# A change to a kernel

A Trainium2 kernel in Tile for eight cores. Each change is traced through the code before it is run; then its result is given, and at the end why.

## The inputs

From the reference program:

~~~python
kernel_name = 'mk_audio_tower_d1_tok_audfeat1024_r4_93ba7c'
~~~

The reference program's inputs, by name, type and shape, before any split over the cores:

~~~text
x: bfloat16 [32, 375, 256]
L0_tok_conv_w: bfloat16 [256, 256, 2]
L0_tok_conv_b: bfloat16 [256]
L0_tok_ln_gamma: bfloat16 [256]
L0_tok_ln_beta: bfloat16 [256]
L0_attn_W_q: bfloat16 [256, 256]
L0_attn_W_k: bfloat16 [256, 256]
L0_attn_W_v: bfloat16 [256, 256]
L0_attn_W_o: bfloat16 [256, 256]
L0_attn_W_down_kv: bfloat16 [256, 64]
L0_attn_W_up_k: bfloat16 [64, 256]
L0_attn_W_up_v: bfloat16 [64, 256]
L0_ffn_gate_w: bfloat16 [16, 256]
L0_ffn_Wg: bfloat16 [16, 1024, 256]
L0_ffn_Wu: bfloat16 [16, 1024, 256]
L0_ffn_Wd: bfloat16 [16, 256, 1024]
L0_ffn_Sg: bfloat16 [512, 256]
L0_ffn_Su: bfloat16 [512, 256]
L0_ffn_Sd: bfloat16 [256, 512]
~~~

## The kernel

This version passes the check below. Parts that the changes do not touch are left out, as marked.

~~~python
from concourse import mybir
import concourse.bass as bass
from concourse.masks import make_identity
from concourse.kernels.custom_comms.mesh import tile_mesh_einops_device
BF = mybir.dt.bfloat16
F16 = mybir.dt.float16
F32 = mybir.dt.float32
I32 = mybir.dt.int32
AF = mybir.ActivationFunctionType
AL = mybir.AluOpType
AX = mybir.AxisListType
SH = ("core_a", "core_b", "hbm")
G8 = [list(range(8))]
NB, T, D = 4, 188, 256
N = NB * T
CAP = 752
TS = [128] * 5 + [112]
EPS = 1e-5
ROW = 288
ITERS = 11
def input_shard_spec():
    return {
        "x": (SH, None, None),
        "L0_ffn_Wg": (SH, None, None),
        "L0_ffn_Wu": (SH, None, None),
        "L0_ffn_Wd": (SH, None, None),
    }
def kernel(tc, ins, outs):
# ... lines 29 to 31 left out
    PE, V, S, P = nc.tensor, nc.vector, nc.scalar, nc.gpsimd
    x = ins["x"]
    table = nc.dram_tensor("tok_table", [8 * 768, ROW // 2], I32)
    dense = nc.dram_tensor("dense_eo", [8 * 768, D], BF)
    fin = nc.dram_tensor("fin_all", [8 * 768, D], BF)
    with tc.sbuf_pool(name="cst", bufs=1) as cst, tc.sbuf_pool(name="wts", bufs=1) as wts:
        S.preload_act_table_set("natural_log_exp_and_others")
        identf = cst.tile([128, 128], F32, name="identf")
        make_identity(nc, identf[:])
        ident = cst.tile([128, 128], BF, name="ident")
        V.tensor_copy(ident[:], identf[:])
        halfI = cst.tile([128, 128], BF, name="halfI")
        V.tensor_scalar(halfI[:], identf[:], 0.5, None, AL.mult)
        ones1 = cst.tile([1, 128], BF, name="ones1")
        V.memset(ones1[:], 1.0)
        epsT = cst.tile([128, 1], F32, name="epsT")
        V.memset(epsT[:], EPS)
        def load_nat(name, src, a, w, eng):
            t = wts.tile([128, a, w], BF, name=name)
            eng.dma_start(out=t[:], in_=src.rearrange("(a p) w -> p a w", p=128))
            return t
        h2 = cst.tile([128, 6, D], F32, name="h2")
        xtab_i = cst.tile([128, 6, ROW // 2], I32, name="xtab")
        P.memset(xtab_i[:, 5, :], 0)
        xtab = xtab_i[:].bitcast(BF)
        xnT = cst.tile([128, 2, 768], BF, name="xnT")
        h2T = cst.tile([128, 2, 768], F32, name="h2T")
        rs2 = cst.tile([128, 6], F32, name="rs2")
        gwT = cst.tile([128, 2, 16], F32, name="gwT")
        scw = cst.tile([128, 94], F32, name="scw")
        bones = cst.tile([128, 128], BF, name="bones")
        tri = cst.tile([128, 128], BF, name="tri")
# ... lines 64 to 66 left out
        P.affine_select(out=tri[:], in_=bones[:], pattern=[[1, 128]], compare_op=AL.is_gt, fill=0.0, base=0, channel_multiplier=-1)
        iot = cst.tile([128, 768], F16, name="iot")
        P.iota(iot[:], pattern=[[1, 768]], base=0, channel_multiplier=0, allow_small_or_imprecise_dtypes=True)
        sval = cst.tile([128, 6], F32, name="sval")
        P.iota(sval[:], pattern=[[128, 6]], base=0, channel_multiplier=1, allow_small_or_imprecise_dtypes=True)
        ones94 = cst.tile([128, 94], BF, name="ones94")
        P.memset(ones94[:], 1.0)
        kv = cst.tile([128, 3], F32, name="kv")
        P.iota(kv[:], pattern=[[1, 3]], base=1, channel_multiplier=0, allow_small_or_imprecise_dtypes=True)
        rc_i = cst.tile([128, 3], I32, name="rc_i")
# ... lines 77 to 79 left out
        with tc.sbuf_pool(name="pa", bufs=1) as pa, tc.sbuf_pool(name="pw", bufs=3) as pw, \
                tc.psum_pool(name="psA", bufs=1) as ps:
            def sm_():
                return ps.tile([128, 512], F32, name="s", bufs=4)
            def mm():
                return ps.tile([128, 512], F32, name="m", bufs=3)
            def mb():
                return ps.tile([128, 1024], BF, name="m", bufs=3)
            def om():
                return ps.tile([128, 512], F32, name="o", bufs=1)
            cw = pa.tile([128, 2, 512], BF, name="cw")
            nc.sync.dma_start(out=cw[:], in_=ins["L0_tok_conv_w"].rearrange("(a p) i k -> p a (i k)", p=128))
            vec3 = pa.tile([1, 3, 256], BF, name="vec3")
            for i, nme in enumerate(("L0_tok_conv_b", "L0_tok_ln_gamma", "L0_tok_ln_beta")):
                P.dma_start(out=vec3[:, i, :], in_=ins[nme].rearrange("(p f) -> p f", p=1))
            xt = pa.tile([128, 6, 512], BF, name="xt")
# ... lines 96 to 121 left out
            wup = wts.tile([64, 2, 256], BF, name="wup")
# ... lines 123 to 126 left out
            gw = wts.tile([16, 256], BF, name="gw")
# ... lines 128 to 136 left out
            wc = pa.tile([128, 4, 256], BF, name="wc")
# ... lines 138 to 148 left out
            gb = pa.tile([128, 512], F32, name="gb")
# ... lines 150 to 152 left out
            xT = pa.tile([128, 6, 4, 128], BF, name="xT")
            for t in range(6):
                n = TS[t]
                pt = ps.tile([128, 1024], BF, name="s", bufs=4)
# ... lines 157 to 163 left out
            wkv = pa.tile([128, 2, 256], BF, name="wkv")
            P.tensor_tensor(wkv[:], wk[:], wv[:], AL.add)
            wkvT = pa.tile([128, 2, 256], BF, name="wkvT")
# ... lines 167 to 172 left out
            wlT = pa.tile([64, 256], BF, name="wlT")
# ... lines 174 to 177 left out
            wqp = pa.tile([128, 2, 4, 4, 32], BF, name="wqp")
            wkp = pa.tile([128, 2, 4, 4, 32], BF, name="wkp")
            P.memset(wqp[:], 0.0)
            P.memset(wkp[:], 0.0)
            wvp = pa.tile([128, 2, 256], BF, name="wvp")
# ... lines 183 to 189 left out
            gwf = pa.tile([16, 256], F32, name="gwf")
            gsum = pa.tile([16, 1], F32, name="gsum")
            V.tensor_scalar(gwf[:], gw[:], 1.0, None, AL.mult, AL.add, accum_out=gsum[:])
            gm = pa.tile([16, 1], F32, name="gm")
# ... lines 194 to 199 left out
            dec = pa.tile([128, 2, T], F32, name="dec")
# ... lines 201 to 208 left out
            onesk = pa.tile([128, 2], F32, name="onesk")
# ... lines 210 to 214 left out
            zT = pa.tile([128, 2, NB, 192], BF, name="zT")
            P.memset(zT[:, :, :, 188:192], 0.0)
            VA = []
            for b in range(NB):
                va = pa.tile([128, 16, 17], BF, name=f"va{b}")
                vb = pa.tile([128, 8, 2, 17], BF, name=f"vb{b}")
                P.memset(va[:, :, 16:17], 1.0)
                P.memset(vb[:], 0.0)
                for hf in range(2):
                    r = slice(64 * hf, 64 * hf + 64)
                    P.tensor_copy(vb[r, :, hf, 16:17], onesk[r, 1:2].unsqueeze(1).broadcast_to([64, 8, 1]))
                VA.append((va, vb))
            rcall = pa.tile([128, NB, 2, 2, 8], F32, name="rcall")
            P.memset(rcall[:], 1.0)
            lgp = pa.tile([128, 6, 16], F32, name="lgp")
            P.memset(lgp[:, 5, :], 0.0)
            fac = pa.tile([128, 192], BF, name="fac")
            facf = pa.tile([128, 192], F32, name="facf")
            P.iota(facf[:], pattern=[[1, 192]], base=-128, channel_multiplier=0, allow_small_or_imprecise_dtypes=True)
            S.activation(facf[:], facf[:], AF.Abs)
            S.activation(fac[:], facf[:], AF.Exp, scale=-0.01)
            h = pa.tile([128, 6, D], F32, name="h")
            z = pa.tile([128, 6, D], BF, name="z")
            def stats(src, n, rs):
                st = pw.tile([128, 6], F32, name="st", bufs=6)
                ag = pw.tile([128, 2], F32, name="ag", bufs=6)
                lv = pw.tile([128, 1], F32, name="lv", bufs=6)
                V.bn_stats(st[0:n], src)
                V.bn_aggr(ag[0:n], st[0:n])
                S.activation(lv[0:n], ag[0:n, 1:2], AF.Ln, bias=epsT[0:n])
                S.activation(rs, lv[0:n], AF.Exp, scale=-0.5)
                return ag
            rsT = pa.tile([128, 2, 6], F32, name="rsT")
            def tok_conv(t, pc):
                n = TS[t]
                PE.matmul(pc[0:n, 0:256], lhsT=ones1[:, 0:n], rhs=vec3[:, 0, :], start=True, stop=False, skip_group_check=True)
                for kt in range(4):
                    ih = kt % 2
                    PE.matmul(pc[0:n, 0:256], lhsT=xT[:, t, kt, 0:n], rhs=wc[:, kt, :], start=False, stop=False, skip_group_check=True)
                    PE.matmul(pc[0:n, ih * 128:ih * 128 + 128], lhsT=xT[:, t, kt, 0:n], rhs=halfI[:], start=False, stop=(kt == 3), skip_group_check=True)
            def tok_z(t):
                n = TS[t]
                pz = mb()
                for i in range(2):
                    PE.transpose(pz[:, i * 128:i * 128 + n], z[0:n, t, i * 128:i * 128 + 128], ident[0:n, 0:n])
                g = t * 128
                while g < t * 128 + n:
                    b = g // T
                    e = min(t * 128 + n, (b + 1) * T)
                    S.copy(zT[:, :, b, g - b * T:e - b * T],
                           pz[:, 0:256].rearrange("p (i c) -> p i c", i=2)[:, :, g - t * 128:e - t * 128])
                    g = e
            def tok(*grp):
                pcs, ags = {}, {}
                for t in grp:
                    pcs[t] = sm_()[:, 0:256]
                    tok_conv(t, pcs[t])
                for t in grp:
                    ags[t] = stats(pcs[t][0:TS[t]], TS[t], rsT[0:TS[t], 0, t:t + 1])
                for t in grp:
                    n = TS[t]
                    V.scalar_tensor_tensor(h[0:n, t, :], pcs[t][0:n], ags[t][0:n, 0:1], gb[0:n, 0:256], AL.subtract, AL.mult)
                for t in grp:
                    n = TS[t]
                    V.scalar_tensor_tensor(h[0:n, t, :], h[0:n, t, :], rsT[0:n, 0, t:t + 1], gb[0:n, 256:512], AL.mult, AL.add)
                for t in grp:
                    ags[t] = stats(h[0:TS[t], t, :], TS[t], rsT[0:TS[t], 1, t:t + 1])
                for t in grp:
                    n = TS[t]
                    V.tensor_scalar(z[0:n, t, :], h[0:n, t, :], ags[t][0:n, 0:1], rsT[0:n, 1, t:t + 1], AL.subtract, AL.mult)
                for t in grp:
                    tok_z(t)
            zero = cst.tile([128, 1536], BF, name="zero")
            P.tensor_scalar(zero[:], xT[:, 0:3, :, :].rearrange("p a b c -> p (a b c)"), 0.0, None, AL.mult)
            for i in range(8):
                nc.sync.dma_start(
                    out=dense[i * 768:(i + 1) * 768, :].rearrange("(p a) d -> p (a d)", p=128),
                    in_=zero[:],
                )
            oT = pa.tile([128, 2, N], BF, name="oT")
            QT, KT, Q2, K2 = [], [], [], []
            def qkv(b):
                qt = pa.tile([128, 4, T], BF, name=f"qt{b}")
                kt_ = pa.tile([128, 4, 192], BF, name=f"kt{b}")
                q2 = pa.tile([128, 4, T], BF, name=f"q2{b}")
                k2 = pa.tile([128, 4, 192], BF, name=f"k2{b}")
                va, vb = VA[b]
                QT.append(qt)
                KT.append(kt_)
                Q2.append(q2)
                K2.append(k2)
                for gp in range(2):
                    gs = slice(gp * 2, gp * 2 + 2)
                    pq, pk = mm(), mm()
                    for gi in range(2):
                        g = gp * 2 + gi
                        for i in range(2):
                            PE.matmul(pq[:, gi * T:(gi + 1) * T], lhsT=wqp[:, i, g, :, :].rearrange("p j d -> p (j d)"), rhs=zT[:, i, b, 0:T], start=(i == 0), stop=(i == 1))
                    for gi in range(2):
                        g = gp * 2 + gi
                        for i in range(2):
                            PE.matmul(pk[:, gi * 192:(gi + 1) * 192], lhsT=wkp[:, i, g, :, :].rearrange("p j d -> p (j d)"), rhs=zT[:, i, b, :], start=(i == 0), stop=(i == 1))
                    S.copy(qt[:, gs, :].rearrange("p a b -> p (a b)"), pq[:, 0:2 * T])
                    V.tensor_copy(kt_[:, gs, :].rearrange("p a b -> p (a b)"), pk[:, 0:384])
                    P.tensor_tensor(q2[:, gs, :], qt[:, gs, :], fac[:, 0:T].unsqueeze(1).broadcast_to([128, 2, T]), AL.mult)
                    P.tensor_tensor(k2[:, gs, :], kt_[:, gs, :], fac[:].unsqueeze(1).broadcast_to([128, 2, 192]), AL.mult)
                pv = mm()
                for i in range(2):
                    PE.matmul(pv[:, 0:256], lhsT=zT[:, i, b, 0:128], rhs=wvp[:, i, :], start=(i == 0), stop=(i == 1))
                for hf in range(2):
                    for i in range(2):
                        PE.matmul(pv[64 * hf:64 * hf + 64, 256:512], lhsT=zT[:, i, b, 128:192], rhs=wvp[:, i, :], start=(i == 0), stop=(i == 1), skip_group_check=True)
                S.copy(va[:, :, 0:16], pv[:, 0:256].rearrange("p (h d) -> p h d", h=16))
                for hf in range(2):
                    r = slice(64 * hf, 64 * hf + 64)
                    (V.tensor_copy if hf else S.copy)(vb[r, :, hf, 0:16], pv[r, 256:512].rearrange("p (m f d) -> p m f d", m=8, f=2)[:, :, hf, :])
            def scores(b, hh):
                qt, kt_, q2, k2 = QT[b], KT[b], Q2[b], K2[b]
                Pt = []
                for u in range(3):
                    su_ = [sm_(), sm_()]
                    for gi in range(2):
                        g = hh * 2 + gi
                        c = gi * T
                        if u < 2:
                            for (kk, qq, q0, q1) in ((kt_, qt, 0, 128), (k2, q2, 128, T)):
                                for bank in range(2):
                                    r = slice(32 * (u * 2 + bank), 32 * (u * 2 + bank) + 16)
                                    PE.matmul(su_[bank][:, c + q0:c + q1], lhsT=kk[r, g, 0:128], rhs=qq[r, g, q0:q1], start=True, stop=True, skip_group_check=True)
                        else:
                            for (kk, qq, q0, q1) in ((k2, q2, 0, 128), (kt_, qt, 128, T)):
                                for bank in range(2):
                                    for hf in range(2):
                                        r = slice(32 * (bank * 2 + hf), 32 * (bank * 2 + hf) + 16)
                                        PE.matmul(su_[bank][64 * hf:64 * hf + 64, c + q0:c + q1], lhsT=kk[r, g, 128:192], rhs=qq[r, g, q0:q1], start=True, stop=True, skip_group_check=True)
                    q0, q1 = (0, 128) if u < 2 else (128, T)
                    pe_ = pw.tile([128, 4, T], BF, name=f"pp{u}")
                    for bank in range(2):
                        sv = su_[bank][:, 0:2 * T].rearrange("p (b q) -> p b q", b=2)[:, :, q0:q1]
                        V.tensor_tensor(sv, sv, dec[:, u // 2, q0:q1].unsqueeze(1).broadcast_to([128, 2, q1 - q0]), AL.mult)
                        S.activation(pe_[:, 2 * bank:2 * bank + 2, :].rearrange("p a q -> p (a q)"), su_[bank][:, 0:2 * T], AF.Exp, scale=1.0 / 16)
                    Pt.append(pe_)
                return Pt
            def pv_out(b, hh, Pt):
                va, vb = VA[b]
                o = om()
                for gi in range(2):
                    g = hh * 2 + gi
                    for m in range(2):
                        for (qi, q0, q1) in ((0, 0, 128), (1, 128, T)):
                            n = q1 - q0
                            c0 = qi * 136 + (gi * 4 + 2 * m) * 17
                            PE.matmul(o[0:n, c0:c0 + 34], lhsT=Pt[2][:, m * 2 + gi, q0:q1], rhs=vb[:, g * 2 + m, :, :].rearrange("p f d -> p (f d)"), start=True, stop=False, skip_group_check=True)
                            for f in range(2):
                                PE.matmul(o[0:n, c0 + 17 * f:c0 + 17 * f + 17], lhsT=Pt[m][:, f * 2 + gi, q0:q1], rhs=va[:, g * 4 + 2 * m + f, :], start=False, stop=True, skip_group_check=True)
                on = pw.tile([128, 2, 128], BF, name="on")
                pt = mb()
                for (qi, n) in ((0, 128), (1, 60)):
                    ov = o[0:n, qi * 136:qi * 136 + 136].rearrange("p (h d) -> p h d", d=17)
                    rc = rcall[0:n, b, hh, qi, :]
                    V.reciprocal(rc, ov[:, :, 16])
                    V.tensor_tensor(on[0:n, qi, :].rearrange("p (h d) -> p h d", d=16), ov[:, :, 0:16],
                                    rc.unsqueeze(2).broadcast_to([n, 8, 16]), AL.mult)
                    PE.transpose(pt[:, qi * 128:qi * 128 + n], on[0:n, qi, :], ident[0:n, 0:n])
                S.copy(oT[:, hh, b * T:(b + 1) * T], pt[:, 0:T])
            agp = {}
            def post_a(t):
                n = TS[t]
                pw_ = mm()
                for i in range(2):
                    PE.matmul(pw_[0:n, 0:256], lhsT=oT[:, i, t * 128:t * 128 + n], rhs=wo[:, i, :], start=(i == 0), stop=(i == 1))
                V.tensor_tensor(h2[0:n, t, :], pw_[0:n, 0:256], h[0:n, t, :], AL.add)
                agp[t] = stats(h2[0:n, t, :], n, rs2[0:n, t:t + 1])
            def post_b(t):
                n = TS[t]
                ph = mm()
                for i in range(2):
                    PE.transpose(ph[:, i * 128:i * 128 + n], h2[0:n, t, i * 128:i * 128 + 128], identf[0:n, 0:n])
                S.copy(h2T[:, :, t * 128:t * 128 + n], ph[:, 0:256].rearrange("p (i c) -> p i c", i=2)[:, :, 0:n])
                for i in range(2):
                    PE.matmul(ph[0:n, 256:272], lhsT=h2T[:, i, t * 128:t * 128 + n], rhs=gwT[:, i, :], start=(i == 0), stop=(i == 1))
                V.tensor_scalar(lgp[0:n, t, :], ph[0:n, 256:272], rs2[0:n, t:t + 1], None, AL.mult)
                V.tensor_scalar(xtab[0:n, t, 0:256], h2[0:n, t, :], agp[t][0:n, 0:1], rs2[0:n, t:t + 1], AL.subtract, AL.mult)
            def post_c(t):
                n = TS[t]
                pt = mb()
                for i in range(2):
                    PE.transpose(pt[:, i * 128:i * 128 + n], xtab[0:n, t, i * 128:i * 128 + 128], ident[0:n, 0:n])
                S.copy(xnT[:, :, t * 128:t * 128 + n], pt[:, 0:256].rearrange("p (i c) -> p i c", i=2)[:, :, 0:n])
            mx = pa.tile([128, 6], F32, name="mx")
            sm = pa.tile([128, 6], F32, name="sm")
            wt = pa.tile([128, 6, 16], F32, name="wt")
            wtT = pa.tile([16, N], F32, name="wtT")
            def gate(t0, t1):
                nt = t1 - t0
                V.tensor_reduce(mx[:, t0:t1], lgp[:, t0:t1, :], AX.X, AL.max)
                V.tensor_tensor(wt[:, t0:t1, :], lgp[:, t0:t1, :], mx[:, t0:t1].unsqueeze(2).broadcast_to([128, nt, 16]), AL.subtract)
                S.activation(wt[:, t0:t1, :], wt[:, t0:t1, :], AF.Exp)
                V.tensor_reduce(sm[:, t0:t1], wt[:, t0:t1, :], AX.X, AL.add)
                V.reciprocal(sm[:, t0:t1], sm[:, t0:t1])
                V.tensor_tensor(wt[:, t0:t1, :], wt[:, t0:t1, :], sm[:, t0:t1].unsqueeze(2).broadcast_to([128, nt, 16]), AL.mult)
                pt = mm()
                w = 0
                for t in range(t0, t1):
                    n = TS[t]
                    PE.transpose(pt[0:16, w:w + n], wt[0:n, t, :], identf[0:n, 0:n])
                    w += n
                S.copy(wtT[:, t0 * 128:t0 * 128 + w], pt[0:16, 0:w])
                P.tensor_copy(xtab[:, t0:t1, 256:288].bitcast(F32), wt[:, t0:t1, :])
            def post(tiles):
                for t in tiles:
                    post_a(t)
                for t in tiles:
                    post_b(t)
            tok(0, 1)
            qkv(0)
            Pt = scores(0, 0)
            tok(2)
            pv_out(0, 0, Pt)
            Pt = scores(0, 1)
            qkv(1)
            pv_out(0, 1, Pt)
            Pt = scores(1, 0)
            tok(3, 4)
            post((0,))
            pv_out(1, 0, Pt)
            Pt = scores(1, 1)
            qkv(2)
            pv_out(1, 1, Pt)
            Pt = scores(2, 0)
            tok(5)
            post((1,))
            pv_out(2, 0, Pt)
            Pt = scores(2, 1)
            qkv(3)
            pv_out(2, 1, Pt)
            Pt = scores(3, 0)
            post((2, 3))
            pv_out(3, 0, Pt)
            Pt = scores(3, 1)
            gate(0, 4)
            for t in range(4):
                post_c(t)
            pv_out(3, 1, Pt)
            post((4, 5))
            gate(4, 6)
            bad = pa.tile([128, 2], BF, name="bad")
            scrf = pa.tile([128, 2, 128], BF, name="scrf")
            rcf = rcall[:].rearrange("p b x q h -> p (b x q h)")
            V.tensor_scalar(scrf[:, 0, :], rcf, 1e-25, None, AL.is_ge, AL.add, accum_out=bad[:, 0:1])
            V.tensor_scalar(scrf[:, 1, :], rcf, 1e25, None, AL.is_le, AL.add, accum_out=bad[:, 1:2])
            onec = pa.tile([128, 1], BF, name="onec")
            P.memset(onec[:], 1.0)
            pf = mm()
            PE.matmul(pf[0:1, 0:2], lhsT=onec[:], rhs=bad[:], start=True, stop=True)
            fl = pa.tile([1, 4], F32, name="fl")
            V.tensor_scalar(fl[:, 0:2], pf[0:1, 0:2], 128 * 128 - 0.5, None, AL.is_ge, AL.add, accum_out=fl[:, 2:3])
            fli = pa.tile([1, 1], I32, name="fli")
            V.tensor_copy(fli[:], fl[:, 2:3])
            ok = nc.values_load(fli[0:1, 0:1], engines=(mybir.EngineType.Pool, mybir.EngineType.Activation, mybir.EngineType.PE, mybir.EngineType.DVE))
            with tc.If(ok < 2):
                with tc.sbuf_pool(name="px", bufs=1) as px:
                    for b in range(NB):
                        va, vb = VA[b]
                        for (qi, q0, n) in ((0, 0, 128), (1, 128, 60)):
                            sx = px.tile([128, 16, T], F32, name="sx")
                            for hp in range(8):
                                p1 = mm()
                                for k in range(2):
                                    hd = hp * 2 + k
                                    g, jj = hd // 4, hd % 4
                                    r = slice(32 * jj, 32 * jj + 16)
                                    PE.matmul(p1[0:n, k * T:(k + 1) * T], lhsT=QT[b][r, g, q0:q0 + n], rhs=KT[b][r, g, 0:T], start=True, stop=True, skip_group_check=True)
                                V.tensor_tensor(sx[0:n, hp * 2:hp * 2 + 2, :], p1[0:n, 0:2 * T].rearrange("p (a k) -> p a k", a=2),
                                                dec[0:n, qi, :].unsqueeze(1).broadcast_to([n, 2, T]), AL.mult)
                            xm = px.tile([128, 3, 16], F32, name="xm")
                            V.tensor_reduce(xm[0:n, 0, :], sx[0:n], AX.X, AL.max)
                            V.tensor_tensor(sx[0:n], sx[0:n], xm[0:n, 0, :].unsqueeze(2).broadcast_to([n, 16, T]), AL.subtract)
                            xp = px.tile([128, 16, T], BF, name="xp")
                            S.activation(xp[0:n], sx[0:n], AF.Exp, scale=1.0 / 16)
                            V.tensor_reduce(xm[0:n, 1, :], xp[0:n], AX.X, AL.add)
                            V.reciprocal(xm[0:n, 2, :], xm[0:n, 1, :])
                            pT = px.tile([128, 16, 128], BF, name="pT")
                            pB = px.tile([128, 8, 128], BF, name="pB")
                            for q in range(2):
                                p2 = mb()
                                for k in range(8):
                                    PE.transpose(p2[:, k * 128:k * 128 + n], xp[0:n, q * 8 + k, 0:128], ident[0:n, 0:n])
                                S.copy(pT[:, q * 8:q * 8 + 8, 0:n], p2[:].rearrange("p (k c) -> p k c", k=8)[:, :, 0:n])
                            p3 = mb()
                            for f in range(2):
                                for m in range(8):
                                    PE.transpose(p3[64 * f:64 * f + 60, m * 128:m * 128 + n], xp[0:n, m * 2 + f, 128:T], ident[0:n, 0:n])
                            for f in range(2):
                                S.copy(pB[64 * f:64 * f + 60, :, 0:n], p3[64 * f:64 * f + 60, :].rearrange("p (k c) -> p k c", k=8)[:, :, 0:n])
                            p4 = mm()
                            for hd in range(16):
                                m, f = hd // 2, hd % 2
                                PE.matmul(p4[0:n, hd * 16:hd * 16 + 16], lhsT=pT[:, hd, 0:n], rhs=va[:, hd, 0:16], start=True, stop=False, skip_group_check=True)
                                PE.matmul(p4[0:n, hd * 16:hd * 16 + 16], lhsT=pB[64 * f:64 * f + 60, m, 0:n], rhs=vb[64 * f:64 * f + 60, m, f, 0:16], start=False, stop=True, skip_group_check=True)
                            xo = px.tile([128, 256], BF, name="xo")
                            V.tensor_tensor(xo[0:n].rearrange("p (h d) -> p h d", d=16), p4[0:n, 0:256].rearrange("p (h d) -> p h d", d=16),
                                            xm[0:n, 2, :].unsqueeze(2).broadcast_to([n, 16, 16]), AL.mult)
                            p5 = mb()
                            for i in range(2):
                                PE.transpose(p5[:, i * 128:i * 128 + n], xo[0:n, i * 128:i * 128 + 128], ident[0:n, 0:n])
                            S.copy(oT[:, :, b * T + q0:b * T + q0 + n], p5[:, 0:256].rearrange("p (i q) -> p i q", i=2)[:, :, 0:n])
                    for t in range(6):
                        post((t,))
                        if t < 4:
                            post_c(t)
                    gate(0, 3)
                    gate(3, 6)
            tile_mesh_einops_device(
                tc, scw[:], wtT[:],
                rearrange="R (S e) (c t) -> S (e R c) t", sizes=dict(e=2, c=8),
                replica_groups=G8, strict_dest=True, stream="a",
            )
            for t in (4, 5):
                post_c(t)
            tile_mesh_einops_device(
                tc, table[:, :].rearrange("(r t p) f -> r t p f", r=8, t=6), xtab_i[:],
                repeat="R p t f -> S R t p f", replica_groups=G8, stream="b",
            )
        with tc.sbuf_pool(name="pb", bufs=1) as pb, tc.sbuf_pool(name="pq", bufs=3) as pq, \
                tc.psum_pool(name="psB", bufs=1, reuse_waits="tile") as ps:
            def mm():
                return ps.tile([128, 512], F32, name="m", bufs=8)
            def mb():
                return ps.tile([128, 1024], BF, name="m", bufs=8)
            evac = [0]
            def tr(name, src, ka, kb):
                dst = pb.tile([128, kb, ka * 128], BF, name=name)
                per = 8 // ka if ka <= 8 else 1
                for b0 in range(0, kb, per):
                    nb = min(per, kb - b0)
                    pt = mb()
                    for bb in range(nb):
                        for a in range(ka):
                            PE.transpose(pt[:, (bb * ka + a) * 128:(bb * ka + a + 1) * 128], src[:, a, (b0 + bb) * 128:(b0 + bb + 1) * 128], ident[:])
                    S.copy(dst[:, b0:b0 + nb, :].rearrange("p a b -> p (a b)"), pt[:, 0:nb * ka * 128])
                return dst
            sgT = tr("sgT", sg, 4, 2)
            suT = tr("suT", su, 4, 2)
            sdT = tr("sdT", sd, 2, 4)
            def glu(name, gT, uT, xTr, ni):
                hT = pb.tile([128, ni, CAP], BF, name=name)
                for i in range(ni):
                    for c in range(2):
                        pg, pu = mm(), mm()
                        for (pp, ww) in ((pg, gT), (pu, uT)):
                            for k in range(2):
                                PE.matmul(pp[:, 0:376], lhsT=ww[:, k, i * 128:i * 128 + 128], rhs=xTr[:, k, c * 376:c * 376 + 376], start=(k == 0), stop=(k == 1))
                        gg = pq.tile([128, 376], BF, name="gg")
                        S.activation(gg[:], pg[:, 0:376], AF.Gelu)
                        V.tensor_tensor(hT[:, i, c * 376:c * 376 + 376], pu[:, 0:376], gg[:], AL.mult)
                return hT
            hS = glu("hS", sgT, suT, xnT, 4)
            for t in range(6):
                n = TS[t]
                pd = mm()
                for i in range(4):
                    PE.matmul(pd[0:n, 0:256], lhsT=hS[:, i, t * 128:t * 128 + n], rhs=sdT[:, i, :], start=(i == 0), stop=(i == 3))
                V.tensor_tensor(h2[0:n, t, :], pd[0:n, 0:256], h2[0:n, t, :], AL.add)
            wT = []
            for e in range(2):
                wT.append((tr(f"wgT{e}", wge[e], 8, 2), tr(f"wuT{e}", wue[e], 8, 2), tr(f"wdT{e}", wde[e], 2, 8)))
            lo = pb.tile([128, 1], F32, name="lo")
            cand = pb.tile([128, 3], F32, name="cand")
            V.memset(lo[:], 0.0)
            V.tensor_scalar(cand[:], kv[:], 0.25, None, AL.mult)
            for it in range(ITERS):
                step = 0.25 ** (it + 1)
                cnt = pq.tile([128, 3], BF, name="cnt")
                for k in range(3):
                    scr = pq.tile([128, 94], BF, name="scr")
# ... lines 591 to 593 left out
                base = pq.tile([128, 3], F32, name="base")
                V.tensor_scalar(base[:], kv[:], step * 0.25, lo[:], AL.mult, AL.add)
                nn = pq.tile([128, 1], F32, name="nn")
                sc3 = pq.tile([128, 3], F32, name="sc3")
                V.tensor_scalar(sc3[:], pc[:, 0:3], CAP - 0.5, None, AL.is_ge, AL.add, accum_out=nn[:])
                if it + 1 < ITERS:
                    ncand = pq.tile([128, 3], F32, name="cand2")
                    V.scalar_tensor_tensor(ncand[:], nn[:].broadcast_to([128, 3]), step, base[:], AL.mult, AL.add)
                    cand = ncand
                nlo = pq.tile([128, 1], F32, name="lo2")
                V.scalar_tensor_tensor(nlo[:], nn[:], step, lo[:], AL.mult, AL.add)
                lo = nlo
            cum = pb.tile([128, 94], F32, name="cum")
            cumt = pb.tile([128, 94], F32, name="cumt")
            gt = pb.tile([128, 94], BF, name="gt")
            ge = pb.tile([128, 94], BF, name="ge")
            sel = pb.tile([128, 94], BF, name="sel")
            tt = pb.tile([128, 94], BF, name="tt")
            cgt = pb.tile([128, 2], BF, name="cgt")
            hi = pb.tile([128, 1], F32, name="hi")
# ... lines 614 to 622 left out
            quota = pb.tile([128, 1], F32, name="quota")
# ... lines 624 to 627 left out
            cntb = pb.tile([128, 1], BF, name="cntb")
# ... lines 629 to 631 left out
            off = pb.tile([128, 1], F32, name="off")
            V.tensor_copy(off[:], po[:, 0:1])
            Gx = pb.tile([128, 96], F16, name="Gx")
            V.tensor_scalar(Gx[:, 0:94], cum[:], off[:], None, AL.add)
            V.tensor_copy(Gx[:, 94:96], rc_i[:, 1:3])
            end = pb.tile([128, 1], F32, name="end")
            V.tensor_scalar(end[:], cum[:, 93:94], off[:], None, AL.add)
            A1 = pb.tile([128, 768], F16, name="A1")
            V.tensor_scalar(A1[:], iot[:], off[:], None, AL.is_ge)
            A = pb.tile([128, 768], F16, name="A")
            V.scalar_tensor_tensor(A[:], iot[:], end[:], A1[:], AL.is_lt, AL.mult)
            idx = pb.tile([128, 12], I32, name="idx")
            for e in range(2):
                jj = pb.tile([128, 6], F32, name=f"jj{e}")
                rcb = pb.tile([128, 6, 2], F32, name=f"rcb{e}")
                for hf in range(2):
# ... lines 648 to 652 left out
                    cmp = pq.tile([128, 3, 94], BF, name="cmp")
# ... lines 654 to 658 left out
            xg_i = pb.tile([128, 12, ROW // 2], I32, name="xg")
# ... lines 660 to 670 left out
            wsl = pb.tile([128, 12], F32, name="wsl")
            eo = pb.tile([128, 12, D], BF, name="eo")
            for e in range(2):
                gT, uT, dT = wT[e]
                xgT = pb.tile([128, 2, 768], BF, name=f"xgT{e}")
# ... lines 676 to 703 left out
            recvs = [pb.tile([128, 8, 3, D], BF, name=f"recv{c}") for c in range(2)]
            evs = [pb.tile([128, 8, 3, D], BF, name=f"ev{c}") for c in range(2)]
            ress = [pb.tile([128, 3, D], BF, name=f"res{c}") for c in range(2)]
            P.memset(ress[1][:, 2, :], 0.0)
            dv = dense[:, :].rearrange("(s t p) d -> s t p d", s=8, t=6)
            for c in range(2):
                with tc.collective(replica_groups=G8, shared_outs=[recvs[c][:]], sems=1, stream=f"a{c}") as cc:
# ... lines 711 to 713 left out
                    for si in scat:
                        tc.add_manual_dep(snd, si.ins.name, mybir.DependencyInfo(mybir.DependencyClass.Sync, mybir.DependencyReason.DATA), reason="scattered rows")
# ... lines 716 to 735 left out
~~~

## The check

Each version is built for the chip and then run in the instruction-level simulator with its race detector on. The run must end, and the outputs must be finite and agree with the reference within bounds. A version can fail by a data race, a semaphore race, a deadlock, NaN or inf, wrong values, a read of memory that it has not written, or a refusal by the build. The simulator fills memory that was never written with NaN and refuses most reads of bytes that still belong to an earlier tile. Tile gives a tile its slot at its first write; tiles of one tag take their slots in the order in which the code first writes them, while other ready work may be reordered; a deadlock over slots is found when the kernel is built.

## Change 1, to the kernel above

~~~diff
--- before.py
+++ after.py
@@ -282,8 +282,6 @@
                 for t in grp:
                     n = TS[t]
                     V.tensor_scalar(z[0:n, t, :], h[0:n, t, :], ags[t][0:n, 0:1], rsT[0:n, 1, t:t + 1], AL.subtract, AL.mult)
-                for t in grp:
-                    tok_z(t)
             zero = cst.tile([128, 1536], BF, name="zero")
             P.tensor_scalar(zero[:], xT[:, 0:3, :, :].rearrange("p a b c -> p (a b c)"), 0.0, None, AL.mult)
             for i in range(8):
@@ -293,31 +291,28 @@
                 )
             oT = pa.tile([128, 2, N], BF, name="oT")
             QT, KT, Q2, K2 = [], [], [], []
-            def qkv(b):
-                qt = pa.tile([128, 4, T], BF, name=f"qt{b}")
-                kt_ = pa.tile([128, 4, 192], BF, name=f"kt{b}")
-                q2 = pa.tile([128, 4, T], BF, name=f"q2{b}")
-                k2 = pa.tile([128, 4, 192], BF, name=f"k2{b}")
+            for b in range(NB):
+                QT.append(pa.tile([128, 4, T], BF, name=f"qt{b}"))
+                KT.append(pa.tile([128, 4, 192], BF, name=f"kt{b}"))
+                Q2.append(pa.tile([128, 4, T], BF, name=f"q2{b}"))
+                K2.append(pa.tile([128, 4, 192], BF, name=f"k2{b}"))
+            def qk(b, gp):
+                gs = slice(gp * 2, gp * 2 + 2)
+                pq, pk = mm(), mm()
+                for gi in range(2):
+                    g = gp * 2 + gi
+                    for i in range(2):
+                        PE.matmul(pq[:, gi * T:(gi + 1) * T], lhsT=wqp[:, i, g, :, :].rearrange("p j d -> p (j d)"), rhs=zT[:, i, b, 0:T], start=(i == 0), stop=(i == 1))
+                S.copy(QT[b][:, gs, :].rearrange("p a b -> p (a b)"), pq[:, 0:2 * T])
+                for gi in range(2):
+                    g = gp * 2 + gi
+                    for i in range(2):
+                        PE.matmul(pk[:, gi * 192:(gi + 1) * 192], lhsT=wkp[:, i, g, :, :].rearrange("p j d -> p (j d)"), rhs=zT[:, i, b, :], start=(i == 0), stop=(i == 1))
+                V.tensor_copy(KT[b][:, gs, :].rearrange("p a b -> p (a b)"), pk[:, 0:384])
+                P.tensor_tensor(Q2[b][:, gs, :], QT[b][:, gs, :], fac[:, 0:T].unsqueeze(1).broadcast_to([128, 2, T]), AL.mult)
+                P.tensor_tensor(K2[b][:, gs, :], KT[b][:, gs, :], fac[:].unsqueeze(1).broadcast_to([128, 2, 192]), AL.mult)
+            def vproj(b):
                 va, vb = VA[b]
-                QT.append(qt)
-                KT.append(kt_)
-                Q2.append(q2)
-                K2.append(k2)
-                for gp in range(2):
-                    gs = slice(gp * 2, gp * 2 + 2)
-                    pq, pk = mm(), mm()
-                    for gi in range(2):
-                        g = gp * 2 + gi
-                        for i in range(2):
-                            PE.matmul(pq[:, gi * T:(gi + 1) * T], lhsT=wqp[:, i, g, :, :].rearrange("p j d -> p (j d)"), rhs=zT[:, i, b, 0:T], start=(i == 0), stop=(i == 1))
-                    for gi in range(2):
-                        g = gp * 2 + gi
-                        for i in range(2):
-                            PE.matmul(pk[:, gi * 192:(gi + 1) * 192], lhsT=wkp[:, i, g, :, :].rearrange("p j d -> p (j d)"), rhs=zT[:, i, b, :], start=(i == 0), stop=(i == 1))
-                    S.copy(qt[:, gs, :].rearrange("p a b -> p (a b)"), pq[:, 0:2 * T])
-                    V.tensor_copy(kt_[:, gs, :].rearrange("p a b -> p (a b)"), pk[:, 0:384])
-                    P.tensor_tensor(q2[:, gs, :], qt[:, gs, :], fac[:, 0:T].unsqueeze(1).broadcast_to([128, 2, T]), AL.mult)
-                    P.tensor_tensor(k2[:, gs, :], kt_[:, gs, :], fac[:].unsqueeze(1).broadcast_to([128, 2, 192]), AL.mult)
                 pv = mm()
                 for i in range(2):
                     PE.matmul(pv[:, 0:256], lhsT=zT[:, i, b, 0:128], rhs=wvp[:, i, :], start=(i == 0), stop=(i == 1))
@@ -328,53 +323,51 @@
                 for hf in range(2):
                     r = slice(64 * hf, 64 * hf + 64)
                     (V.tensor_copy if hf else S.copy)(vb[r, :, hf, 0:16], pv[r, 256:512].rearrange("p (m f d) -> p m f d", m=8, f=2)[:, :, hf, :])
-            def scores(b, hh):
+            def score(b, hh, u):
                 qt, kt_, q2, k2 = QT[b], KT[b], Q2[b], K2[b]
-                Pt = []
-                for u in range(3):
-                    su_ = [sm_(), sm_()]
+                su_ = [sm_(), sm_()]
+                near = [(kt_, qt, 0, 128), (k2, q2, 128, T)] if u < 2 else [(kt_, qt, 128, T), (k2, q2, 0, 128)]
+                for (kk, qq, q0, q1) in near:
                     for gi in range(2):
                         g = hh * 2 + gi
                         c = gi * T
-                        if u < 2:
-                            for (kk, qq, q0, q1) in ((kt_, qt, 0, 128), (k2, q2, 128, T)):
-                                for bank in range(2):
-                                    r = slice(32 * (u * 2 + bank), 32 * (u * 2 + bank) + 16)
-                                    PE.matmul(su_[bank][:, c + q0:c + q1], lhsT=kk[r, g, 0:128], rhs=qq[r, g, q0:q1], start=True, stop=True, skip_group_check=True)
-                        else:
-                            for (kk, qq, q0, q1) in ((k2, q2, 0, 128), (kt_, qt, 128, T)):
-                                for bank in range(2):
-                                    for hf in range(2):
-                                        r = slice(32 * (bank * 2 + hf), 32 * (bank * 2 + hf) + 16)
-                                        PE.matmul(su_[bank][64 * hf:64 * hf + 64, c + q0:c + q1], lhsT=kk[r, g, 128:192], rhs=qq[r, g, q0:q1], start=True, stop=True, skip_group_check=True)
-                    q0, q1 = (0, 128) if u < 2 else (128, T)
-                    pe_ = pw.tile([128, 4, T], BF, name=f"pp{u}")
-                    for bank in range(2):
-                        sv = su_[bank][:, 0:2 * T].rearrange("p (b q) -> p b q", b=2)[:, :, q0:q1]
-                        V.tensor_tensor(sv, sv, dec[:, u // 2, q0:q1].unsqueeze(1).broadcast_to([128, 2, q1 - q0]), AL.mult)
-                        S.activation(pe_[:, 2 * bank:2 * bank + 2, :].rearrange("p a q -> p (a q)"), su_[bank][:, 0:2 * T], AF.Exp, scale=1.0 / 16)
-                    Pt.append(pe_)
-                return Pt
-            def pv_out(b, hh, Pt):
+                        for bank in range(2):
+                            if u < 2:
+                                r = slice(32 * (u * 2 + bank), 32 * (u * 2 + bank) + 16)
+                                PE.matmul(su_[bank][:, c + q0:c + q1], lhsT=kk[r, g, 0:128], rhs=qq[r, g, q0:q1], start=True, stop=True, skip_group_check=True)
+                            else:
+                                for hf in range(2):
+                                    r = slice(32 * (bank * 2 + hf), 32 * (bank * 2 + hf) + 16)
+                                    PE.matmul(su_[bank][64 * hf:64 * hf + 64, c + q0:c + q1], lhsT=kk[r, g, 128:192], rhs=qq[r, g, q0:q1], start=True, stop=True, skip_group_check=True)
+                q0, q1 = (0, 128) if u < 2 else (128, T)
+                pe_ = pw.tile([128, 4, T], BF, name=f"pp{u}")
+                for bank in range(2):
+                    sv = su_[bank][:, 0:2 * T].rearrange("p (b q) -> p b q", b=2)[:, :, q0:q1]
+                    V.tensor_tensor(sv, sv, dec[:, u // 2, q0:q1].unsqueeze(1).broadcast_to([128, 2, q1 - q0]), AL.mult)
+                    S.activation(pe_[:, 2 * bank:2 * bank + 2, :].rearrange("p a q -> p (a q)"), su_[bank][:, 0:2 * T], AF.Exp, scale=1.0 / 16)
+                return pe_
+            def pv_mm(b, hh, Pt, o, gi):
                 va, vb = VA[b]
-                o = om()
-                for gi in range(2):
-                    g = hh * 2 + gi
-                    for m in range(2):
-                        for (qi, q0, q1) in ((0, 0, 128), (1, 128, T)):
-                            n = q1 - q0
-                            c0 = qi * 136 + (gi * 4 + 2 * m) * 17
-                            PE.matmul(o[0:n, c0:c0 + 34], lhsT=Pt[2][:, m * 2 + gi, q0:q1], rhs=vb[:, g * 2 + m, :, :].rearrange("p f d -> p (f d)"), start=True, stop=False, skip_group_check=True)
-                            for f in range(2):
-                                PE.matmul(o[0:n, c0 + 17 * f:c0 + 17 * f + 17], lhsT=Pt[m][:, f * 2 + gi, q0:q1], rhs=va[:, g * 4 + 2 * m + f, :], start=False, stop=True, skip_group_check=True)
+                g = hh * 2 + gi
+                for m in range(2):
+                    for (qi, q0, q1) in ((0, 0, 128), (1, 128, T)):
+                        n = q1 - q0
+                        c0 = qi * 136 + (gi * 4 + 2 * m) * 17
+                        PE.matmul(o[0:n, c0:c0 + 34], lhsT=Pt[2][:, m * 2 + gi, q0:q1], rhs=vb[:, g * 2 + m, :, :].rearrange("p f d -> p (f d)"), start=True, stop=False, skip_group_check=True)
+                        for f in range(2):
+                            PE.matmul(o[0:n, c0 + 17 * f:c0 + 17 * f + 17], lhsT=Pt[m][:, f * 2 + gi, q0:q1], rhs=va[:, g * 4 + 2 * m + f, :], start=False, stop=True, skip_group_check=True)
+            def pv_norm(b, hh, o):
                 on = pw.tile([128, 2, 128], BF, name="on")
+                for (qi, n) in ((0, 128), (1, 60)):
+                    V.reciprocal(rcall[0:n, b, hh, qi, :], o[0:n, qi * 136:qi * 136 + 136].rearrange("p (h d) -> p h d", d=17)[:, :, 16])
+                for (qi, n) in ((0, 128), (1, 60)):
+                    ov = o[0:n, qi * 136:qi * 136 + 136].rearrange("p (h d) -> p h d", d=17)
+                    V.tensor_tensor(on[0:n, qi, :].rearrange("p (h d) -> p h d", d=16), ov[:, :, 0:16],
+                                    rcall[0:n, b, hh, qi, :].unsqueeze(2).broadcast_to([n, 8, 16]), AL.mult)
+                return on
+            def pv_tr(b, hh, on):
                 pt = mb()
                 for (qi, n) in ((0, 128), (1, 60)):
-                    ov = o[0:n, qi * 136:qi * 136 + 136].rearrange("p (h d) -> p h d", d=17)
-                    rc = rcall[0:n, b, hh, qi, :]
-                    V.reciprocal(rc, ov[:, :, 16])
-                    V.tensor_tensor(on[0:n, qi, :].rearrange("p (h d) -> p h d", d=16), ov[:, :, 0:16],
-                                    rc.unsqueeze(2).broadcast_to([n, 8, 16]), AL.mult)
                     PE.transpose(pt[:, qi * 128:qi * 128 + n], on[0:n, qi, :], ident[0:n, 0:n])
                 S.copy(oT[:, hh, b * T:(b + 1) * T], pt[:, 0:T])
             agp = {}
@@ -421,43 +414,62 @@
                     w += n
                 S.copy(wtT[:, t0 * 128:t0 * 128 + w], pt[0:16, 0:w])
                 P.tensor_copy(xtab[:, t0:t1, 256:288].bitcast(F32), wt[:, t0:t1, :])
-            def post(tiles):
-                for t in tiles:
-                    post_a(t)
-                for t in tiles:
-                    post_b(t)
             tok(0, 1)
-            qkv(0)
-            Pt = scores(0, 0)
             tok(2)
-            pv_out(0, 0, Pt)
-            Pt = scores(0, 1)
-            qkv(1)
-            pv_out(0, 1, Pt)
-            Pt = scores(1, 0)
-            tok(3, 4)
-            post((0,))
-            pv_out(1, 0, Pt)
-            Pt = scores(1, 1)
-            qkv(2)
-            pv_out(1, 1, Pt)
-            Pt = scores(2, 0)
-            tok(5)
-            post((1,))
-            pv_out(2, 0, Pt)
-            Pt = scores(2, 1)
-            qkv(3)
-            pv_out(2, 1, Pt)
-            Pt = scores(3, 0)
-            post((2, 3))
-            pv_out(3, 0, Pt)
-            Pt = scores(3, 1)
-            gate(0, 4)
-            for t in range(4):
-                post_c(t)
-            pv_out(3, 1, Pt)
-            post((4, 5))
-            gate(4, 6)
+            tok_z(0)
+            tok_z(1)
+            qk(0, 0)
+            tok_z(2)
+            qk(0, 1)
+            vproj(0)
+            def L(f, *a):
+                return lambda: f(*a)
+            fill = {
+                (0, 0): [[L(tok, 3)], [L(qk, 1, 0)], []],
+                (0, 1): [[L(tok_z, 3), L(tok, 4)], [L(qk, 1, 1)], [L(vproj, 1)]],
+                (1, 0): [[L(tok_z, 4), L(tok, 5)], [L(qk, 2, 0)], []],
+                (1, 1): [[L(post_a, 0)], [L(tok_z, 5), L(post_b, 0)], [L(qk, 2, 1)]],
+                (2, 0): [[L(vproj, 2)], [L(post_c, 0)], []],
+                (2, 1): [[L(qk, 3, 0)], [L(post_a, 1)], [L(post_b, 1)]],
+                (3, 0): [[L(qk, 3, 1)], [L(vproj, 3)], [L(post_c, 1)]],
+                (3, 1): [[L(post_a, 2)], [L(post_a, 3)], [L(post_b, 2), L(post_b, 3)]],
+            }
+            with tc.manual_schedule(engines={mybir.EngineType.PE}):
+                prev = None
+                for b in range(NB):
+                    for hh in range(2):
+                        f = fill[(b, hh)]
+                        Pt = [score(b, hh, 0)]
+                        if prev:
+                            o = om()
+                            pv_mm(*prev, o, 0)
+                        for x_ in f[0]:
+                            x_()
+                        Pt.append(score(b, hh, 1))
+                        if prev:
+                            pv_mm(*prev, o, 1)
+                            on = pv_norm(prev[0], prev[1], o)
+                        for x_ in f[1]:
+                            x_()
+                        Pt.append(score(b, hh, 2))
+                        if prev:
+                            pv_tr(prev[0], prev[1], on)
+                        for x_ in f[2]:
+                            x_()
+                        prev = (b, hh, Pt)
+                o = om()
+                pv_mm(*prev, o, 0)
+                pv_mm(*prev, o, 1)
+                on = pv_norm(prev[0], prev[1], o)
+                gate(0, 4)
+                post_c(2)
+                post_c(3)
+                pv_tr(prev[0], prev[1], on)
+                post_a(4)
+                post_a(5)
+                post_b(4)
+                post_b(5)
+                gate(4, 6)
             bad = pa.tile([128, 2], BF, name="bad")
             scrf = pa.tile([128, 2, 128], BF, name="scrf")
             rcf = rcall[:].rearrange("p b x q h -> p (b x q h)")
@@ -520,7 +532,8 @@
                                 PE.transpose(p5[:, i * 128:i * 128 + n], xo[0:n, i * 128:i * 128 + 128], ident[0:n, 0:n])
                             S.copy(oT[:, :, b * T + q0:b * T + q0 + n], p5[:, 0:256].rearrange("p (i q) -> p i q", i=2)[:, :, 0:n])
                     for t in range(6):
-                        post((t,))
+                        post_a(t)
+                        post_b(t)
                         if t < 4:
                             post_c(t)
                     gate(0, 3)
~~~

### Trace

1. Hunks in order.
 - `tok` loses its trailing `tok_z` loop (touches `zT`, tag "m").
 - `qkv` becomes `qk(b, gp)` and `vproj(b)`; `QT/KT/Q2/K2` are created up front in `pa`. Shapes are the same, and `S.copy(QT…)` moves ahead of the `pk` matmuls.
 - `scores` becomes `score(b, hh, u)` with the near/far loop outside `gi` (tag "s", `pp{u}`).
 - `pv_out` becomes `pv_mm` per `gi`, `pv_norm` and `pv_tr` (tags "o", "on", "m").
 - `post` is deleted. The drive sequence becomes a `fill` table under `tc.manual_schedule(engines={PE})`.
 - In the `If` body, `post((t,))` becomes `post_a(t)`, `post_b(t)`.

2. Is every `zT` column written before its `qk`? With T=188, batch 0 is tokens 0..187 (tiles 0, 1), batch 1 is 188..375 (tiles 1, 2), batch 2 is 376..563 (tiles 2, 3, 4) and batch 3 is 564..751 (tiles 4, 5).
 - `tok_z(0)` and `tok_z(1)` precede `qk(0, 0)`, and `tok_z(2)` precedes the loop, so `qk(1, 0)` in (0,0) is covered.
 - `tok_z(3)` is in (0,1)[0] after `tok(3)` in (0,0)[0]. `tok_z(4)` is in (1,0)[0] after `tok(4)` in (0,1)[0]. `qk(2, 0)` follows in (1,0)[1].
 - `tok_z(5)` is in (1,1)[1] after `tok(5)` in (1,0)[0], and `qk(3, 0)` is in (2,1)[0].
 - Columns 188..191 come from `P.memset(zT[:, :, :, 188:192], 0.0)`.
 Every read has an earlier writer.

3. Does each `score` find its group of heads? `score(b, hh, ·)` uses g = 2hh, 2hh+1, which is exactly `qk(b, hh)`.
 - (0,0) and (0,1): both written before the loop.
 - (1,0): `qk(1, 0)` in (0,0)[1]. (1,1): `qk(1, 1)` in (0,1)[1].
 - (2,0): (1,0)[1]. (2,1): `qk(2, 1)` in (1,1)[2].
 - (3,0): (2,1)[0]. (3,1): `qk(3, 1)` in (3,0)[0].
 The halves written late are other `gs` slices of the same tile. A conservative tracker could only add a wait pointing backwards in the code, so no value is lost.

4. `vproj` against `pv_mm`. `pv_mm` of (b,0) runs in iteration (b,1).
 - `vproj(0)` is before the loop.
 - `vproj(1)` is in (0,1)[2], and (1,0) is consumed in (1,1).
 - `vproj(2)` is in (2,0)[0], consumed in (2,1).
 - `vproj(3)` is in (3,0)[1], consumed in (3,1).
 The ones columns are still set by the kept `VA` block.

5. Could `post_a` read `oT` too early? `pv_tr(b, hh)` runs one iteration after its scores, following u=2 and before `f[2]`.
 - `post_a(0)` needs (0,0) and (0,1), transposed in (0,1) and (1,0). It runs in (1,1)[0].
 - `post_a(1)` covers 128..255, so it needs batch 1 too. (1,1) is transposed in (2,0), and `post_a(1)` runs in (2,1)[1].
 - `post_a(2)` covers 256..383, reaching batch 2 at 376. (2,1) is transposed in (3,0), and `post_a(2)` runs in (3,1)[0].
 - `post_a(3)` covers 384..511, inside batch 2.
 - `post_a(4)` and `post_a(5)` follow the last `pv_tr`.
 The tightest is tile 2, one iteration clear.

6. `post_b`, `post_c`, `gate`. `post_b(0)` follows `post_a(0)`; `post_c(0)` is in (2,0)[1] and `post_c(1)` in (3,0)[2], after `post_b(1)` in (2,1)[2]. `gate(0, 4)` follows `post_b(2)` and `post_b(3)` in (3,1)[2]. `post_c(2)` and `post_c(3)` follow; 4 and 5 remain with the kept loop after the first collective call. `gate` writes xtab columns 256:288 while `post_c` reads 0:256, so the moved `post_c(0)` takes nothing from `gate`.

7. PSUM columns in `score`. For u<2, near writes c+0..127 for c=0 and 188, then far writes c+128..187: all 376 columns. For u=2, near is c+128..187 and far is c+0..127, each for both 64-partition halves. Each matmul has `start=True, stop=True`; the PSUM page of the Trainium skill says such a flag clears bits and not data, so finished columns survive the new order. The two banks use different row tiles; in u=2 two row tiles share a bank, but hf=0 writes quadrants 0–1 and hf=1 quadrants 2–3. That page measures the collision per bank × quadrant, so they do not meet.

8. PSUM groups in `pv_mm`. Each group opens with the 34-column `Pt[2]` matmul and finishes its two 17-column additions before the next `start=True` in that bank. Columns: qi=0, gi=0, m=0 gives c0=0; the last, qi=1, gi=1, m=1, gives 136+6·17=238, ending at 272. Fill work between gi=0 and gi=1 goes to tags "s" and "m", which are other banks. Could a gi=1 start destroy gi=0? All gi=0 groups are closed by then, and data is kept.

9. Normalisation. `pv_norm` writes both reciprocals into disjoint `rcall` slices and then multiplies; `on` rows 0..127 and 0..59 are written, and `pv_tr` reads just those. `pt` columns 0..187 are filled, and the copy reads `0:T`. The multiply has one PSUM input, `ov`; `rcall` is in SBUF.

10. Does a fixed PE order create a slot cycle? Live tiles in code order:
 - "s" (4): `score` holds two until its exponentials; a `tok(3)` takes one. Their releases are DVE and ACT reads depending only on earlier PE work.
 - "m" (3): `qk` takes two, `post_b` one (its PE matmul waits on an ACT copy of its own transposes), `pv_tr` one, allocated inside `pv_tr`. So no "m" tile is held open across fill items.
 - "o" (1): written from gi=0 on, released by `pv_norm` in the same iteration. `score(b, hh, 1)` and `f[0]` lie between, and none uses "o".
 - `pp{u}` (3): the previous and current sets, two live. "on" (3): one live.
 - "ag" (6): `agp[0]` spans `tok_z(5)` only; `agp[2]` and `agp[3]` coexist, two live.
 Each wait points backwards in code order, and same-tag first writes keep code order, so no cycle forms.

11. Names and arguments. `prev = (b, hh, Pt)` unpacks into `pv_mm(b, hh, Pt, o, gi)`. `Pt` is complete when `prev` is set. `L(f, *a)` binds its own `f`, so the loop's `f` does not leak in. `o` and `on` are assigned under the same `if prev` that reads them. `qkv`, `scores` and `pv_out` have no printed caller left, and `post` is replaced in the `If`. The up-front tiles carry distinct names, as the `va{b}` tiles do, with unchanged bytes.

12. In the `If`, `post_a(t)` then `post_b(t)` equals the old one-tile `post`. `QT`, `KT`, `va` and `vb` are complete before it. Neither `If` nor the collectives sit inside the manual block.

13. Weighing. Dependencies, columns and slots all close. The riskiest new access is `post_a(2)` reading `oT` columns 376..383, closed by `pv_tr(prev[0], prev[1], on)` for (2,1) in iteration (3,0). What remains is how the builder treats `tc.manual_schedule`. The forecast is a pass, with a slot deadlock as the residual risk.

Verdict before the run: it passes the check (chance of passing: 86 in 100).

### Result

The version passed the check.

## Why change 1 passed

A near version read memory that it had not written, or went out of bounds:

~~~text
concourse.bass_interp.WorkerFailure: Worker process crashed during simulation: 1 (exit code 1), 2 (exit code 1), 3 (exit code 1), 4 (exit code 1), 5 (exit code 1), 6 (exit code 1), 7 (exit code 1), 8 (exit code 1)
Worker 1 raised RuntimeError: Attempt to read data for sbuf tensor oT_358 (id: 75) accessed memory that's uninitialized
(The other workers' errors are in this exception's `raised`, and on stderr.)
~~~

From that version to this one:

~~~diff
--- before.py
+++ after.py
@@ -428,8 +428,8 @@
                 (0, 0): [[L(tok, 3)], [L(qk, 1, 0)], []],
                 (0, 1): [[L(tok_z, 3), L(tok, 4)], [L(qk, 1, 1)], [L(vproj, 1)]],
-                (1, 0): [[L(tok_z, 4), L(tok, 5)], [L(post_a, 0)], []],
-                (1, 1): [[L(qk, 2, 0)], [L(tok_z, 5), L(post_b, 0)], []],
-                (2, 0): [[L(qk, 2, 1)], [L(vproj, 2)], [L(post_a, 1)]],
-                (2, 1): [[L(qk, 3, 0)], [L(post_b, 1)], [L(post_c, 0)]],
+                (1, 0): [[L(tok_z, 4), L(tok, 5)], [L(qk, 2, 0)], []],
+                (1, 1): [[L(post_a, 0)], [L(tok_z, 5), L(post_b, 0)], [L(qk, 2, 1)]],
+                (2, 0): [[L(vproj, 2)], [L(post_c, 0)], []],
+                (2, 1): [[L(qk, 3, 0)], [L(post_a, 1)], [L(post_b, 1)]],
                 (3, 0): [[L(qk, 3, 1)], [L(vproj, 3)], [L(post_c, 1)]],
                 (3, 1): [[L(post_a, 2)], [L(post_a, 3)], [L(post_b, 2), L(post_b, 3)]],
~~~

The easiest break is `post_a` reading `oT` before `pv_tr` has filled both halves. The transposes now run one iteration late. `S.copy(oT[:, hh, b * T:(b + 1) * T], pt[:, 0:T])` for (0,1) is issued in iteration (1,0), after `score(b, hh, 2)` and before `f[2]`. `post_a(0)` multiplies `oT[:, i, 0:128]` for i = 0 and 1, so it needs that copy.

The passing table holds `(1, 1): [[L(post_a, 0)], ...`, one iteration after the copy.

The near version held `L(post_a, 0)` as `f[1]` of (1, 0). That slot comes after `pv_norm` but before `pv_tr(prev[0], prev[1], on)`. Half 0 was written in (0,1); `oT[:, 1, 0:128]` had no writer yet. Its message is a read of uninitialized memory in `oT_358`. The message does not name the reader. Of the `post_a` entries in the differing lines, the other, `L(post_a, 1)` as `f[2]` of (2, 0), stands after `pv_tr` for (1,1), so `post_a(0)` is the reader.

The rule comes from code and message: a matmul's read written ahead of the first writer of its bytes gets no dependency on that writer, and the simulator refuses the unwritten bytes. The simulator pass does not settle anything about a chip; chip behaviour is not run.

The trace in hindsight. Step 5 decided it: it placed `pv_tr` "following u=2 and before `f[2]`" and checked each `post_a` against it.

Step 5 is false in "The tightest is tile 2, one iteration clear": `post_a(4)` directly follows the last `pv_tr`, with nothing between. `post_a(0)` is also closer than tile 2, since `f[2]` of (1, 0) is empty while that of (3, 0) holds `post_c(1)`. Step 13's riskiest access, "`post_a(2)` reading `oT`", inherits this; the near version broke at `post_a(0)`.

Step 10's "`agp[0]` spans `tok_z(5)` only" is false: `score(1, 1, 1)`, `pv_mm` and `pv_norm` stand between too. None takes an "ag" tile.

The open doubt about `tc.manual_schedule` and a slot deadlock is settled for the build and the simulator.

To carry over. When a software pipeline delays a producer by an iteration, place each consumer in the fill table against the exact slot where the producer is issued, including its position within the iteration, and check every half that the consumer reads.
